# A change to a kernel

A Trainium2 kernel in raw Bass. Each change is traced through the code before it is run; then its result is given, and at the end why.

## The inputs

From the reference program:

~~~python
kernel_name = 'mk_xattn_ffn_d2_seqx_r4_4f4fe9'
~~~

The reference program's inputs, by name, type and shape:

~~~text
x: float32 [16, 256, 256]
ctx_1024: float32 [16, 256, 256]
L0_xattn_Wk: float32 [256, 256]
L0_xattn_Wv: float32 [256, 256]
L0_xattn_bv: float32 [256]
L0_xattn_Wq: float32 [256, 256]
L0_xattn_bq: float32 [256]
L0_xattn_Wo: float32 [256, 256]
L0_xattn_bo: float32 [256]
L0_ffn_ln_g: float32 [256]
L0_ffn_ln_b: float32 [256]
L0_ffn_wq: float32 [256, 256]
L0_ffn_wk: float32 [256, 256]
L0_ffn_wv: float32 [256, 256]
L0_ffn_wo: float32 [256, 256]
L0_ffn_gate_w: float32 [8, 256]
L0_ffn_w1: float32 [8, 256, 1024]
L0_ffn_b1: float32 [8, 1024]
L0_ffn_w2: float32 [8, 1024, 256]
L0_ffn_b2: float32 [8, 256]
L1_xattn_Wq: float32 [256, 256]
L1_xattn_bq: float32 [256]
L1_xattn_Wk: float32 [256, 256]
L1_xattn_bk: float32 [256]
L1_xattn_Wv: float32 [256, 256]
L1_xattn_bv: float32 [256]
L1_ffn_wq: float32 [256, 256]
L1_ffn_bq: float32 [256]
L1_ffn_wk: float32 [256, 256]
L1_ffn_bk: float32 [256]
L1_ffn_wv: float32 [256, 256]
L1_ffn_bv: float32 [256]
L1_ffn_wo: float32 [256, 256]
L1_ffn_bo: float32 [256]
L1_ffn_ln1_g: float32 [256]
L1_ffn_ln1_b: float32 [256]
L1_ffn_ln2_g: float32 [256]
L1_ffn_ln2_b: float32 [256]
L1_ffn_wr: float32 [256, 8]
L1_ffn_w1: float32 [8, 256, 1024]
L1_ffn_b1: float32 [8, 1024]
L1_ffn_w2: float32 [8, 1024, 256]
L1_ffn_b2: float32 [8, 256]
~~~

## The kernel

This version passes the check below. Parts that the changes do not touch are left out, as marked.

~~~python
from contextlib import ExitStack
from itertools import product as product_of
import concourse.bass as bass
from concourse import mybir
F32 = mybir.dt.float32
F32R = mybir.dt.float32r
I32 = mybir.dt.int32
ALU = mybir.AluOpType
ACT = mybir.ActivationFunctionType
AX = mybir.AxisListType.X
P = 128
EPS = 1e-5
SLOT = 32
PARTS = 3
MROW = PARTS * SLOT
C_MASK = {8: 0, 16: 4}
C_SEL, C_HALF, C_EPS, C_FIRST, C_BASE, C_TRI, C_IDENT, C_ALL = 8, 12, 16, 20, 28, 36, 164, 292
def now(eng, value):
    eng.compute_val(value)
    return value
# ... lines 21 to 24 left out
class Events:
    def __init__(self, sem, names):
        self.sem, self.names, self.done = sem, names.split(), []
    def start(self, eng):
        eng.sem_inc(self.sem, 1)
    def before(self, rnd):
        return rnd * len(self.names) + 1
    def at(self, rnd, name):
        return rnd * len(self.names) + self.names.index(name) + 2
    def tick(self, name):
        assert self.names[len(self.done) % len(self.names)] == name, (self.names, self.done, name)
        self.done.append(name)
        return self.sem, 1
class Heads:
    def __init__(self, name, width, D, sem):
        self.width = width
        self.nh = SLOT // width
        self.slots = D // SLOT
        self.pairs = self.nh // 2
        self.units = 2 * self.pairs
        self.heads = D // width
        self.groups = self.heads // 4
        self.scale = float(width) ** -0.5
# ... lines 48 to 52 left out
        self.rows = sem(f"{name}_rows")
        self.st = sem(f"{name}_st")
# ... lines 55 to 97 stand in the diff
    DC, FC = D // P, FD // P
    assert S == 2 * P and DC == 2 and FC == 8 and B % NE == 0
# ... lines 100 to 102 left out
    tok_d = scratch["tokens"].rearrange("(b t p) d -> b p t d", p=P, t=2)
    w1_d = a["L0_ffn_w1"].rearrange("e (c p) f -> e p c f", p=P)
    w2_d = a["L0_ffn_w2"].rearrange("e (f p) d -> e p f d", p=P)
    with ExitStack() as stack:
        def sb(name, shape, dt=F32):
            return stack.enter_context(nc.sbuf_tensor(name, shape, dt))
        def tile(name, dt=F32):
            return sb(name, [P, 2, D], dt)
        MA, WA, MC, WvC = tile("MA"), tile("WA"), tile("MC"), tile("WvC")
# ... lines 112 to 118 stand in the diff
        bqbk = sb("bqbk", [P, 1])
        X0, CX, XB, X1, X1c, Yc, X2, X3, XF, N, Y, YB = (
            tile(n) for n in ("X0", "CX", "XB", "X1", "X1c", "Yc", "X2", "X3", "XF", "N", "Y", "YB"))
        nT, cxT, qT, PR, pT, cT, AOT, XFT, H2, RES = (
            tile(n) for n in ("nT", "cxT", "qT", "PR", "pT", "cT", "AOT", "XFT", "H2", "RES"))
        AO = {8: tile("AO0"), 16: tile("AO1")}
        zT, prT, H2T, XP, YD = pT, AOT, XFT, XF, X2
        QH, QL, KH, KL = (t[:, :, :].bitcast(F32R) for t in (PR, cT, qT, AOT))
        diag = sb("diag", [P, 2, P])
        bn, mv = sb("bn", [P, 2, 6]), sb("mv", [P, 2, 2])
        uw, rr = sb("uw", [P, 4]), sb("rr", [P, 4])
        st = sb("st", [P, 20])
        W1, W2, B2 = sb("W1", [P, DC, FD]), sb("W2", [P, FC, D]), sb("B2", [P, 1, D])
        HT = sb("HT", [P, FC, 2 * P])
        KS = HT[:, :, :].rearrange("p (c g) t -> p c g t", c=DC)
        KSs = HT
        QS = {8: sb("QS0", [P, 8, D], F32R), 16: sb("QS1", [P, 8, D], F32R)}
        KM = {8: sb("KM0", [P, 8, 4, D], F32R), 16: sb("KM1", [P, 8, 2, D], F32R)}
        MX, MH, MT = sb("MX", [P, 2, 2, 4]), sb("MH", [P, 2, 2, 4], F32R), sb("MT", [P, 2, 2, P])
        PT = sb("PT", [P, 8, 2, D])
        VA = {w: sb(f"VA{w}", [P, 2, D // w * (w + 1) + SLOT - w - 1]) for w in (8, 16)}
# ... lines 140 to 152 stand in the diff
        s_load, s_zero, s_cst, s_setpe, s_set = (sem(n) for n in ("s_load", "s_zero", "s_cst", "s_setpe", "s_set"))
        s_x, s_cxA, s_cxC, s_w, s_store = (sem(n) for n in ("s_x", "s_cxA", "s_cxC", "s_w", "s_store"))
        s_stack = {(s, w): sem(f"s_stack_{w}{s}") for s in "BD" for w in "kq"}
        STACKED = 16 * PARTS * 4
        h0, h1 = Heads("h0", 8, D, sem), Heads("h1", 16, D, sem)
        pe = {"A": Events(sem("pe_A"), "nT cxT qT s pT cT o"),
              "B1": Events(sem("pe_B1"), "nT k q v"), "HB": Events(sem("pe_HB"), "os0 os1 os2 os3"),
# ... lines 160 to 166 stand in the diff
               "C": Events(sem("dve_C"), "bn mv uw n cxT c0 c max mxs mxc nb z rs diag pT x"),
               "D1": Events(sem("dve_D1"), "bn mv uw y n kl ql v"), "HD": Events(sem("dve_HD"), "rh0 os0 rh1 os1"),
# ... lines 169 to 175 stand in the diff
        def wait(eng, table, part, rnd, name):
            eng.wait_ge(table[part].sem, table[part].at(rnd, name))
# ... lines 178 to 192 left out
        def _(sp):
# ... lines 194 to 202 left out
            def ready(table, part, rnd, name):
                value = now(sp, table[part].at(rnd, name))
                sp.wait_ge(s_cst, 1)
                sp.wait_ge(table[part].sem, value)
# ... lines 207 to 216 left out
            sp.sem_inc(s_store, 16)
            def stacks(part, s, width, b):
                for w, name, parts, heads_, rests_ in (("k", "kl", (0, 0, 1), KH, KL), ("q", "ql", (0, 1, 0), QH, QL)):
# ... lines 220 to 222 left out
                    for k, rest in enumerate(parts):
                        for g in range(4):
                            src = (rests_ if rest else heads_)[g * SLOT:(g + 1) * SLOT, :, :].bitcast(F32)
# ... lines 226 to 233 stand in the diff
                else:
                    ready(pe, "A", b, "cT")
                    load_cx(1, s_cxA)
                    ready(dve, "A", b, "n")
# ... lines 238 to 259 stand in the diff
                    load_cx(nb, s_cxA)
                    load_x(nb)
# ... lines 262 to 283 stand in the diff
            def ready(sem_, value):
                wait_first(g, (s_cst, 1), sem_, value)
# ... lines 286 to 292 left out
            def power(part, b):
                ready(dve[part].sem, dve[part].at(b, "uw"))
                g.tensor_tensor(rr[:, :], uw[:, :], cst[:, C_HALF:C_HALF + 4], ALU.pow).then_inc(*pool[part].tick("r"))
            g.wait_ge(s_load, NLOAD)
            g.wait_ge(s_set, NSET)
            for events in pool.values():
# ... lines 299 to 316 stand in the diff
                g.tensor_copy(X1c[:, :, :], X1[:, :, :]).then_inc(*pool["HB"].tick("x1"))
# ... lines 318 to 362 stand in the diff
            t.wait_ge(s_load, NLOAD)
            t.wait_ge(s_cst, 2)
            def turn(b, src):
                for c in range(2):
                    for r in range(2):
                        i = t.transpose(halves(b)[:, c, r * P:(r + 1) * P], src[:, r, c * P:(c + 1) * P], ident)
                return i
            def product(b, lhsT, rhs, m=2, last=True):
                for o in range(m):
# ... lines 372 to 378 stand in the diff
            turn(4, raw["WkC"]).then_inc(s_setpe, 1)
            product(5, raw["WqA"], raw["WkA"]).then_inc(s_setpe, 1)
            t.wait_ge(s_set, 4)
            product(6, raw["WvA"], nT).then_inc(s_setpe, 1)
# ... lines 383 to 391 stand in the diff
            i.then_inc(s_setpe, 1)
            for c in range(2):
                i = mm(bank[2][:, 0:D], col("L0_xattn_bv", c).broadcast_to([P, P]), nT[:, c, :], start=c == 0, stop=c == 1)
# ... lines 395 to 398 left out
            t.wait_ge(s_set, NSET)
            for events in pe.values():
                events.start(t)
            def heads(part, before, s, h, b):
# ... lines 403 to 447 left out
                for q in range(h.groups // 2):
                    half, r = divmod(q, 2)
                    if q == 0:
                        t.wait_ge(h.os, base["group"] + h.groups)
                    if q >= 2:
                        wait(t, dve, part, b, f"os{q - 2}")
                    for k in range(4):
                        x = t.transpose(bank[q % 2][:, k * P:(k + 1) * P], OS[:, 4 * half + k, r * P:(r + 1) * P], ident)
                    x.then_inc(*pe[part].tick(f"os{q}"))
                    if q == h.groups // 2 - 1:
# ... lines 458 to 469 stand in the diff
                t.wait_ge(s_cxA, b * 16 + 16)
                turn(7, CX).then_inc(*E.tick("cxT"))
                yield
                wait(t, act, "A", b, "nT")
                product(6, MA, nT).then_inc(*E.tick("qT"))
                yield
                wait(t, act, "A", b, "qT")
                wait(t, dve, "A", b, "cxT")
                product(7, qT, cxT).then_inc(*E.tick("s"))
                yield
                wait(t, act, "A", b, "exp")
                turn(6, PR).then_inc(*E.tick("pT"))
                yield
                wait(t, dve, "A", b, "pT")
                product(7, CX, pT).then_inc(*E.tick("cT"))
                yield
# ... lines 486 to 491 stand in the diff
                yield
                wait(t, act, "B1", b, "zT")
                product(7, wB["wk"], zT).then_inc(*E.tick("k"))
                product(6, wB["wq"], zT).then_inc(*E.tick("q"))
# ... lines 496 to 503 stand in the diff
                if isinstance(b, int) and b == 0:
                    wait(t, dve, "B1", 1, "v")
                else:
                    wait(t, dve, "D2", b - 1, "lg")
                turn(6, AO[8]).then_inc(*E.tick("aoT"))
                yield
                wait(t, dve, "B2", b, "aoT")
                product(7, AOT, wB["wo"]).then_inc(*E.tick("wo"))
                yield
                wait(t, dve, "B2", b, "xf")
                turn(6, XF).then_inc(*E.tick("xfT"))
                yield
                wait(t, dve, "B2", b, "xfT")
                t.wait_ge(s_w, b * 48 + 48)
                for k in range(4):
# ... lines 519 to 530 stand in the diff
                turn(6, N).then_inc(*E.tick("nT"))
                t.wait_ge(s_cxC, b * 16 + 16)
                turn(7, CX).then_inc(*E.tick("cxT"))
                yield
                wait(t, act, "C", b, "nT")
                product(6, MC, nT).then_inc(*E.tick("qT"))
                yield
                wait(t, pool, "C", b, "prT")
                wait(t, dve, "C", b, "cxT")
# ... lines 540 to 548 left out
                wait(t, dve, "C", b, "pT")
                for o in range(2):
                    for c in range(2):
                        mm(halves(6)[:, o, :], CX[:, c, o * P:(o + 1) * P], pT[:, c, :], start=c == 0, stop=False)
                    for r in range(2):
                        x = mm(halves(6)[:, o, r * P:(r + 1) * P], N[:, r, o * P:(o + 1) * P], diag[:, r, :], start=False, stop=r == 1)
                x.then_inc(*E.tick("cT"))
                yield
# ... lines 557 to 562 stand in the diff
                yield
                wait(t, act, "D1", b, "zT")
                product(6, wD["wk"], zT).then_inc(*E.tick("k"))
                product(7, wD["wq"], zT).then_inc(*E.tick("q"))
# ... lines 567 to 574 stand in the diff
                if last:
                    wait(t, dve, "D1", b, "v")
                else:
                    wait(t, dve, "B1", b + 2, "v")
                turn(6, AO[16]).then_inc(*E.tick("aoT"))
                yield
                wait(t, dve, "D2", b, "aoT")
# ... lines 582 to 589 stand in the diff
                    for c in range(2):
# ... lines 591 to 597 stand in the diff
            v.wait_ge(s_cst, 2)
            for w in VA:
                v.memset(VA[w][:, :, 0:D // w * (w + 1)].rearrange("p k (h d) -> p k h d", d=w + 1)[:, :, :, w:w + 1], 1.0)
                nh = SLOT // w
# ... lines 602 to 608 stand in the diff
                v.tensor_copy(dst[:, :, :], halves(b)).then_inc(s_set, 1)
            for n, (dst, b) in enumerate(((MA, 5), (WA, 6), (MC, 7))):
# ... lines 611 to 617 stand in the diff
            v.tensor_tensor(rowA[:, 0, :], bank[2][:, 0:D], rowA[:, 0, :], ALU.add).then_inc(s_set, 1)
            v.wait_ge(s_setpe, 11)
            v.tensor_copy(rowu[:, 0, :], bank[3][:, 0:D]).then_inc(s_set, 1)
            v.wait_ge(s_set, NSET)
# ... lines 622 to 639 left out
            def take(part, bnk, dst, b, name):
                wait(v, pe, part, b, name)
                v.tensor_copy(dst[:, :, :], halves(bnk)).then_inc(*dve[part].tick(name))
# ... lines 643 to 661 left out
            def heads(part, h, b):
                E, Q = dve[part], QS[h.width]
                base = {n: now(v, b * k) for n, k in dict(scored=h.slots * h.units, slot=h.slots).items()}
                for i, p in product_of(range(h.slots + 3), range(h.pairs)):
                    if i < h.slots:
                        for u in range(2 * p, 2 * p + 2):
                            r, pair = divmod(u, h.pairs)
                            n = i * h.units + u
                            v.wait_ge(h.scored, base["scored"] + (n + 1))
                            v.tensor_reduce(MX[:, i % 2, r, 2 * pair:2 * pair + 2], halves(n % 2), AX, ALU.max).then_inc(h.maxed, 1)
                    if 1 <= i <= h.slots and p == 0:
                        v.wait_ge(h.turned, base["slot"] + i)
                        v.tensor_copy(Q[MROW:P, i - 1, :], bank[5][MROW:P, 0:D]).then_inc(h.rows, 1)
                    if i < h.slots and p == h.pairs - 1:
                        v.wait_ge(h.maxed, base["scored"] + (i + 1) * h.units)
                        v.tensor_scalar(MH[:, i % 2, :, 0:h.nh], MX[:, i % 2, :, 0:h.nh], -1.0, None, ALU.mult).then_inc(h.negated, 1)
                        v.wait_ge(h.negated, base["slot"] + (i + 1))
                        if i >= 2:
                            v.wait_ge(h.turned, base["slot"] + (i - 1))
                        v.tensor_copy(MT[:, i % 2, :, MROW:MROW + h.nh], MH[:, i % 2, :, 0:h.nh].bitcast(F32))
                        v.scalar_tensor_tensor(MT[:, i % 2, :, MROW + 4:MROW + 4 + h.nh], MX[:, i % 2, :, 0:h.nh], -1.0,
                                               MH[:, i % 2, :, 0:h.nh].bitcast(F32), ALU.mult, ALU.subtract).then_inc(h.parted, 1)
                    yield
                per = 16 * h.width
                for q in range(h.groups // 2):
                    half, r = divmod(q, 2)
                    ps = bank[q % 2][:, :].rearrange("p (g j d) -> p g j d", g=4, j=4)
                    wait(v, pe, part, b, f"os{q}")
                    v.reciprocal(rh[:, q, :, :], ps[:, :, :, h.width]).then_inc(*E.tick(f"rh{q}"))
                    wait(v, dve, part, b, f"rh{q}")
                    v.tensor_tensor(AO[h.width][:, r, half * per:(half + 1) * per].rearrange("p (g j d) -> p g j d", g=4, j=4), ps[:, :, :, 0:h.width],
                                    rh[:, q, :, :].unsqueeze(3).broadcast_to([P, 4, 4, h.width]), ALU.mult).then_inc(*E.tick(f"os{q}"))
                    yield
            def lin1(b):
                E = dve["A"]
                v.wait_ge(s_x, b * 16 + 16)
                moments("A", X0, b)
# ... lines 699 to 704 stand in the diff
                wait(v, pe, "A", b, "s")
                v.tensor_reduce(st[:, 0:2], halves(7), AX, ALU.max).then_inc(*E.tick("max"))
                wait(v, dve, "A", b, "max")
                v.tensor_scalar(st[:, 2:4], st[:, 0:2], -float(D) ** -0.5, None, ALU.mult).then_inc(*E.tick("nb"))
                yield
                take("A", 6, pT, b, "pT")
                v.reciprocal(st[:, 6:8], st[:, 4:6]).then_inc(*E.tick("rs"))
                yield
                yield
                wait(v, pe, "A", b, "o")
                wait(v, pool, "A", b, "xb")
                wait(v, dve, "A", b, "rs")
                for r in range(2):
                    x = v.scalar_tensor_tensor(X1[:, r, :], halves(6)[:, r, :], st[:, 6 + r:7 + r], XB[:, r, :], ALU.mult, ALU.add)
# ... lines 719 to 722 left out
                E = dve["B1"]
                wait(v, pool, "B1", b, "r")
# ... lines 725 to 735 stand in the diff
                take("B2", 6, AOT, b, "aoT")
                yield
                wait(v, pe, "B2", b, "wo")
                wait(v, pool, "HB", b, "y")
                v.tensor_tensor(XF[:, :, :], halves(7), Yc[:, :, :], ALU.add).then_inc(*E.tick("xf"))
# ... lines 741 to 748 stand in the diff
                wait(v, dve, "B2", b, "x")
                moments("C", X2, b)
                yield
# ... lines 752 to 757 stand in the diff
                for r in range(2):
                    x = v.tensor_tensor_reduce(out=PR[:, r, :], in0=N[:, r, :], in1=rowu[:, 0, :], scale=1.0, scalar=0.0,
                                               op0=ALU.mult, op1=ALU.add, accum_out=st[:, 10 + r:11 + r])
                x.then_inc(*E.tick("c0"))
                wait(v, dve, "C", b, "c0")
                v.tensor_scalar(st[:, 10:12], st[:, 10:12], bqbk[:, 0:1], None, ALU.add).then_inc(*E.tick("c"))
                yield
                wait(v, pe, "C", b, "s")
                v.tensor_reduce(st[:, 0:2], halves(6), AX, ALU.max).then_inc(*E.tick("max"))
# ... lines 767 to 792 left out
                E = dve["D1"]
                wait(v, pool, "D1", b, "r")
# ... lines 795 to 805 stand in the diff
                take("D2", 6, AOT, b, "aoT")
                yield
                wait(v, pe, "D2", b, "wo")
                wait(v, pool, "D1", b, "yb")
                v.tensor_tensor(XP[:, :, :], halves(7), YB[:, :, :], ALU.add).then_inc(*E.tick("xp"))
                wait(v, dve, "D2", b, "xp")
                moments("D2", XP, b)
                yield
# ... lines 814 to 825 stand in the diff
            for events in act.values():
                events.start(s_)
            def take(part, bnk, dst, b, name, tick=None):
                wait(s_, pe, part, b, name)
                s_.activation(dst[:, :, :], halves(bnk), ACT.Copy).then_inc(*act[part].tick(tick or name))
            def take_cols(part, bnk, dst, b, name, tick, scale=None, bias=None):
                wait(s_, pe, part, b, name)
                for c in range(2):
# ... lines 834 to 845 stand in the diff
                    s_.wait_ge(h.pv, base["group"] + (grp + 1))
                    s_.activation(OS[:, grp, :], bank[4][:, 0:D], ACT.Copy).then_inc(h.os, 1)
                for i, p in product_of(range(h.slots + 3), range(h.pairs)):
                    for j in range(2 * p, 2 * p + 2) if 2 <= i <= h.slots + 1 else ():
                        n = (i - 2) * h.nh + j
                        s_.wait_ge(h.st, base["head"] + (n + 1))
                        if n >= 8:
                            s_.wait_ge(h.pv, base["group"] + (n // 4 - 1))
                        s_.activation(PT[:, n % 8, :, :], halves(2 + n % 2), ACT.Exp, scale=h.scale).then_inc(h.exp, 1)
                    if i >= 3 and p == h.pairs - 1 and (i - 2) * h.nh % 4 == 0:
                        outputs((i - 2) * h.nh // 4 - 1)
                    yield
# ... lines 858 to 864 stand in the diff
                yield
                wait(s_, dve, "A", b, "nb")
                for r in range(2):
                    x = s_.activation(PR[:, r, :], halves(7)[:, r, :], ACT.Exp, bias=st[:, 2 + r:3 + r], scale=float(D) ** -0.5, accum_out=st[:, 4 + r:5 + r])
                x.then_inc(*act["A"].tick("exp"))
                yield
# ... lines 871 to 898 stand in the diff
                yield
                wait(s_, dve, "C", b, "nb")
                for r in range(2):
                    x = s_.activation(PR[:, r, :], halves(6)[:, r, :], ACT.Exp, bias=st[:, 2 + r:3 + r], accum_out=st[:, 4 + r:5 + r])
                x.then_inc(*act["C"].tick("exp"))
                for r in range(2):
                    x = s_.activation(st[:, 8 + r:9 + r], bank[7][:, r:r + 1], ACT.Exp, bias=st[:, 2 + r:3 + r])
                x.then_inc(*act["C"].tick("pn"))
                yield
# ... lines 908 to 926 stand in the diff
    NE, _, FD = a["L1_ffn_w1"].shape
    NT, DC, FC = T // P, D // P, FD // P
# ... lines 929 to 936 left out
    tok_d = scratch["tokens"].rearrange("(n p) d -> n p d", p=P)
# ... lines 938 to 941 left out
    with ExitStack() as stack:
        def sb(name, shape, dt=F32):
            return stack.enter_context(nc.sbuf_tensor(name, shape, dt))
# ... lines 945 to 955 left out
        b1rows, b1T = sb("b1rows2", [NE * FC, P]), sb("b1T2", [P, NE, FC])
# ... lines 957 to 977 left out
        def _(sp):
# ... lines 979 to 989 left out
            with sp.Fori(0, NE // 2) as k:
# ... lines 991 to 993 left out
                nxt = [now(sp, (k * 2 + 2 + i) % NE) for i in range(2)]
# ... lines 995 to 1017 left out
        def _(g):
# ... lines 1019 to 1036 left out
        def _(t):
            mm = t.matmul
# ... lines 1039 to 1078 left out
        def _(s_):
# ... lines 1080 to 1092 left out
        def _(v):
# ... lines 1094 to 1185 left out
def program(nc, a, out):
    B, S, D = a["x"].shape
    T, NE = B * S, a["L1_ffn_w1"].shape[0]
    CAP = -(-T // 4)
    scratch = {n: nc.dram_tensor(f"{n}_dram", (r, D), F32, kind="Internal").ap()
               for n, r in (("residual", T), ("tokens", T), ("slots", NE * CAP), ("outputs", NE * CAP))}
    with ExitStack() as stack:
        def sem(name):
            return stack.enter_context(nc.semaphore(name))
        cst_t = stack.enter_context(nc.sbuf_tensor("cst", [P, C_ALL], F32))
        ones_t = stack.enter_context(nc.sbuf_tensor("ones", [P, P], F32))
        logits = stack.enter_context(nc.sbuf_tensor("logits", [P, T // P, NE], F32))
        bank = [stack.enter_context(nc.psum_tensor(f"bank{i}", [P, 512], F32)) for i in range(8)]
        ident, ones = cst_t[:, C_IDENT:C_IDENT + P], ones_t[:, :]
# ... lines 1200 to 1217 left out
def kernel(**inputs):
# ... lines 1219 to 1225 left out
    B, S, _ = named["x"].shape
# ... lines 1227 to 1234 left out
~~~

## The check

Each version is built for the chip and then run in the instruction-level simulator with its race detector on. The run must end, and the outputs must be finite and agree with the reference within bounds. A version can fail by a data race, a semaphore race, a deadlock, NaN or inf, wrong values, a read of memory that it has not written, or a refusal by the build. The simulator fills memory that was never written with NaN and refuses most reads of bytes that still belong to an earlier tile.

## Change 1, to the kernel above

~~~diff
--- before.py
+++ after.py
@@ -55,43 +55,46 @@
         self.exp = sem(f"{name}_exp")
         self.pv = sem(f"{name}_pv")
         self.os = sem(f"{name}_os")
-def weave(main, side, n_main, n_side):
-    done, early = 0, n_side - MASKS if n_side > MASKS else 0
+def chain(*threads):
+    for thread in threads:
+        yield from thread
+def steps(thread, n):
+    for _ in range(n):
+        next(thread)
+def weave(main, side, n_main, n_side, tail):
+    done = 0
     for i in range(n_main):
         next(main)
-        while done < early and done * (n_main - TAIL[n_main]) < (i + 1) * early:
-            next(side)
-            done += 1
-        if done >= early and i >= n_main - MASKS and done < n_side:
+        while done < n_side and done * (n_main - tail) < (i + 1) * n_side:
             next(side)
             done += 1
     for _ in range(done, n_side):
         next(side)
-    assert next(main, None) is None and next(side, None) is None
-def chain(*threads):
-    for thread in threads:
-        yield from thread
-LIN1, LIN2, POST, HEADS_B, HEADS_D = 12, 19, 5, 26, 13
-MASKS, TAIL = 2, {HEADS_B: 4, HEADS_D: 3}
-def schedule(fori, n, lin1, lin2, post, heads_b, heads_d):
-    def first_half(r, b=True, p=True, l=True, last=False):
-        side = chain(*([post(r - 2, r >= n if isinstance(r, int) else False)] if p else []), *([lin2(r - 1, not last)] if l else []))
-        weave(heads_b(r) if b else iter(()), side, HEADS_B if b else 0, POST * p + LIN2 * l)
-    def second_half(r, d=True, l=True):
-        weave(heads_d(r - 1) if d else iter(()), lin1(r + 1) if l else iter(()), HEADS_D * d, LIN1 * l)
-    second_half(-1, d=False)
-    first_half(0, p=False, l=False)
-    second_half(0, d=False)
-    first_half(1, p=False)
-    second_half(1)
+def idle(n):
+    return iter([0] * n)
+LIN1, LIN2, POST, HEADS_B, HEADS_D = 12, 18, 5, 26, 13
+def schedule(fori, n, lin1, lin2, post, heads_b, heads_d, masks_b, masks_d):
+    def round_(r, b=True, p=True, l=True, d=True, ahead=True, last=False):
+        nxt = lin1(r + 1) if ahead else iter(())
+        side = post(r - 2, last) if p else iter(())
+        steps(side, 3 if p else 0)
+        if b:
+            masks_b(r)
+        side = chain(side, lin2(r - 1, ahead) if l else iter(()), (next(nxt) for _ in range(2 * ahead)))
+        weave(heads_b(r) if b else iter(()), side, HEADS_B * b, (POST - 3) * p + LIN2 * l + 2 * ahead, TAIL_B)
+        steps(nxt, 2 * ahead)
+        if d:
+            masks_d(r - 1)
+        weave(heads_d(r - 1) if d else iter(()), nxt, HEADS_D * d, (LIN1 - 4) * ahead, TAIL_D)
+    round_(-1, b=False, p=False, l=False, d=False)
+    round_(0, p=False, l=False, d=False)
+    round_(1, p=False)
     with fori(2, n - 1) as r:
-        first_half(r)
-        second_half(r)
-    first_half(n - 1, last=True)
-    second_half(n - 1, l=False)
-    first_half(n, b=False, last=True)
-    second_half(n, l=False)
-    first_half(n + 1, b=False, l=False)
+        round_(r)
+    round_(n - 1, ahead=False)
+    round_(n, b=False, ahead=False, last=True)
+    round_(n + 1, b=False, l=False, d=False, ahead=False, last=True)
+TAIL_B, TAIL_D = 2, 3
 def layers(nc, a, scratch, sem, ident, ones, cst, logits, bank):
     B, S, D = a["x"].shape
     NE, _, FD = a["L0_ffn_w1"].shape
@@ -112,7 +115,7 @@
         wB = {n: tile(f"wB_{n}") for n in ("wq", "wk", "wv", "wo")}
         wD = {n: tile(f"wD_{n}") for n in ("wq", "wk", "wv", "wo")}
         wr = sb("wr", [P, DC, NE])
-        cols, b1T = sb("cols", [P, 20]), sb("b1T", [P, B, FC])
+        cols, b1T = sb("cols", [P, 24]), sb("b1T", [P, B, FC])
         rowA, rowbvC, rowu, rowbvD, rowboD, rowg2, rowb2 = (
             sb(n, [P, 1, D]) for n in ("rowA", "rowbvC", "rowu", "rowbvD", "rowboD", "rowg2", "rowb2"))
         qkbias = sb("qkbias", [P, 4])
@@ -140,13 +143,15 @@
         OS = sb("OS", [P, 8, D])
         rh = sb("rh", [P, 4, 4, 4])
         raw = {n: PT[:, i, :, :] for i, n in enumerate(("WqA", "WkA", "WvA", "WoA", "WqC", "WkC"))}
-        vecs, b1rows = OS[0:20, 0, 0:P], OS[:, 1, 0:P]
+        vecs, b1rows = OS[0:24, 0, 0:P], OS[:, 1, 0:P]
         def halves(b):
             return bank[b][:, :].rearrange("p (c t) -> p c t", c=2)
         def row(t):
             return t[:, :, :].broadcast_to([P, 2, D])
         COLS = ["L0_xattn_bv", "L0_xattn_bq", "L0_ffn_ln_g", "L0_ffn_ln_b", "L1_xattn_bq", "L1_xattn_bk",
-                "L1_ffn_bq", "L1_ffn_bk", "L1_ffn_ln1_g", "L1_ffn_ln1_b"]
+                "L1_ffn_bq", "L1_ffn_bk", "L1_ffn_ln1_g", "L1_ffn_ln1_b",
+                "L1_ffn_ln2_g", "L1_ffn_ln2_b"]
+        NV = 2 * len(COLS)
         def col(name, c):
             i = 2 * COLS.index(name) + c
             return cols[:, i:i + 1]
@@ -160,7 +165,7 @@
               "B2": Events(sem("pe_B2"), "aoT wo xfT f0 f1 f2 f3 y"),
               "C": Events(sem("pe_C"), "nT cxT qT self s pT cT o"),
               "D1": Events(sem("pe_D1"), "nT k q v"), "HD": Events(sem("pe_HD"), "os0 os1"),
-              "D2": Events(sem("pe_D2"), "aoT wo h2T lg")}
+              "D2": Events(sem("pe_D2"), "aoT wo nT lg")}
         dve = {"A": Events(sem("dve_A"), "bn mv uw n cxT max nb pT rs x"),
                "B1": Events(sem("dve_B1"), "bn mv uw y n kl ql v"), "HB": Events(sem("dve_HB"), "rh0 os0 rh1 os1 rh2 os2 rh3 os3"),
                "B2": Events(sem("dve_B2"), "aoT xf xfT x"),
@@ -169,7 +174,7 @@
                "D2": Events(sem("dve_D2"), "aoT xp bn mv uw n h2T lg")}
         pool = {"A": Events(sem("pool_A"), "r xb"), "B1": Events(sem("pool_B1"), "r"), "HB": Events(sem("pool_HB"), "x1 y"),
                 "B2": Events(sem("pool_B2"), "xb"), "C": Events(sem("pool_C"), "r xb prT"), "D1": Events(sem("pool_D1"), "r yb"),
-                "D2": Events(sem("pool_D2"), "r res g h2")}
+                "D2": Events(sem("pool_D2"), "r g h2 res")}
         act = {"A": Events(sem("act_A"), "nT qT exp cT"), "B1": Events(sem("act_B1"), "zT kh qh mask0 mask1"),
                "B2": Events(sem("act_B2"), "f0 f1 f2 f3"), "C": Events(sem("act_C"), "nT qT exp pn cT"),
                "D1": Events(sem("act_D1"), "zT kh qh mask0 mask1")}
@@ -226,8 +231,7 @@
                             sp.dma_start(dst[k * SLOT:(k + 1) * SLOT, :, g, :].bitcast(F32), src).then_inc(s_stack[s, w], 16)
             def lin1(b):
                 first = isinstance(b, int) and b == 0
-                for _ in range(6):
-                    yield
+                yield from idle(6)
                 if not first:
                     ready(pe, "A", b, "cT")
                     load_cx(now(sp, b - 1), s_cxC)
@@ -238,22 +242,19 @@
                     ready(pool, "A", b, "xb")
                     load_x(1)
                 yield
-                yield
+                yield from idle(3)
                 stacks("B1", "B", 8, b)
                 yield
-                for _ in range(3):
-                    yield
+                yield
             def lin2(b, more):
-                for _ in range(8):
-                    yield
+                yield from idle(6)
                 if not (isinstance(b, int) and b == B - 1):
                     nb = now(sp, b + 1)
                     ready(pe, "B2", b, "y")
                     ready(pool, "B2", b, "xb")
                     load_w(nb)
                 yield
-                for _ in range(4):
-                    yield
+                yield from idle(5)
                 ready(pe, "C", b, "cT")
                 if more:
                     nb = now(sp, b + 2)
@@ -262,22 +263,19 @@
                 elif b == B - 2:
                     load_cx(B - 1, s_cxC)
                 yield
-                yield
+                yield from idle(3)
                 stacks("D1", "D", 16, b)
                 yield
-                for _ in range(3):
-                    yield
+                yield
             def post(b, last):
-                yield
-                yield
+                yield from idle(2)
+                ready(pool, "D2", b, "h2")
+                sp.dma_start(tok_d[now(sp, b)], H2[:, :, :]).then_inc(s_store, 16)
                 ready(pool, "D2", b, "res")
                 sp.dma_start(res_d[now(sp, b)], RES[:, :, :]).then_inc(s_store, 16)
-                ready(pool, "D2", b, "h2")
-                sp.dma_start(tok_d[now(sp, b)], H2[:, :, :]).then_inc(s_store, 16)
-                yield
-                yield
-                yield
-            schedule(sp.Fori, B, lin1, lin2, post, lambda b: iter([0] * HEADS_B), lambda b: iter([0] * HEADS_D))
+                yield
+                yield from idle(2)
+            schedule(sp.Fori, B, lin1, lin2, post, lambda b: idle(HEADS_B), lambda b: idle(HEADS_D), lambda b: None, lambda b: None)
             sp.wait_ge(s_store, 16 + B * 32)
         @block.gpsimd
         def _(g):
@@ -299,18 +297,16 @@
                 events.start(g)
             def lin1(b):
                 power("A", b)
+                yield
                 ready(dve["A"].sem, dve["A"].at(b, "n"))
                 g.tensor_tensor(XB[:, :, :], X0[:, :, :], row(rowA), ALU.add).then_inc(*pool["A"].tick("xb"))
                 yield
-                for _ in range(5):
-                    yield
+                yield from idle(5)
                 power("B1", b)
                 yield
-                for _ in range(5):
-                    yield
+                yield from idle(4)
             def heads_b(b):
-                for _ in range(HEADS_B - 1):
-                    yield
+                yield from idle(HEADS_B - 1)
                 if not (isinstance(b, int) and b == 0):
                     ready(dve["B2"].sem, dve["B2"].at(b - 1, "x"))
                 ready(dve["B1"].sem, dve["B1"].at(b, "n"))
@@ -318,45 +314,42 @@
                 g.tensor_copy(Yc[:, :, :], Y[:, :, :]).then_inc(*pool["HB"].tick("y"))
                 yield
             def lin2(b, more):
-                for _ in range(3):
-                    yield
+                yield from idle(3)
                 ready(s_w, b * 48 + 48)
                 ready(pool["HB"].sem, pool["HB"].at(b, "x1"))
                 ready(pool["D2"].sem, pool["D2"].before(b))
                 g.tensor_tensor(XB[:, :, :], X1c[:, :, :], row(B2), ALU.add).then_inc(*pool["B2"].tick("xb"))
-                for _ in range(4):
-                    yield
+                yield
+                yield from idle(2)
                 power("C", b)
                 yield
                 ready(dve["C"].sem, dve["C"].at(b, "n"))
                 g.tensor_tensor(XB[:, :, :], X2[:, :, :], row(rowbvC), ALU.add).then_inc(*pool["C"].tick("xb"))
                 yield
+                yield
                 ready(act["C"].sem, act["C"].at(b, "qT"))
                 g.tensor_tensor(prT[:, :, :], qT[:, :, :], nT[:, :, :], ALU.mult).then_inc(*pool["C"].tick("prT"))
                 yield
-                for _ in range(3):
-                    yield
+                yield from idle(3)
                 power("D1", b)
                 yield
                 ready(dve["D1"].sem, dve["D1"].at(b, "y"))
                 g.tensor_tensor(YB[:, :, :], YD[:, :, :], row(rowboD), ALU.add).then_inc(*pool["D1"].tick("yb"))
                 yield
-                for _ in range(4):
-                    yield
+                yield from idle(3)
             def post(b, last):
                 yield
                 power("D2", b)
                 yield
                 ready(s_store, 16 + b * 32)
-                g.tensor_tensor(RES[:, :, :], X3[:, :, :], XP[:, :, :], ALU.add).then_inc(*pool["D2"].tick("res"))
                 ready(dve["D2"].sem, dve["D2"].at(b, "n"))
                 g.tensor_tensor(XB[:, :, :], N[:, :, :], row(rowg2), ALU.mult).then_inc(*pool["D2"].tick("g"))
                 ready(pool["D2"].sem, pool["D2"].at(b, "g"))
                 g.tensor_tensor(H2[:, :, :], XB[:, :, :], row(rowb2), ALU.add).then_inc(*pool["D2"].tick("h2"))
-                yield
-                yield
-                yield
-            schedule(g.Fori, B, lin1, lin2, post, heads_b, lambda b: iter([0] * HEADS_D))
+                g.tensor_tensor(RES[:, :, :], X3[:, :, :], XP[:, :, :], ALU.add).then_inc(*pool["D2"].tick("res"))
+                yield
+                yield from idle(2)
+            schedule(g.Fori, B, lin1, lin2, post, heads_b, lambda b: idle(HEADS_D), lambda b: None, lambda b: None)
         @block.tensor
         def _(t):
             mm = t.matmul
@@ -372,7 +365,7 @@
                     for c in range(2):
                         i = mm(halves(b)[:, o, :], lhsT[:, c, o * P:(o + 1) * P], rhs[:, c, :], start=c == 0, stop=last and c == 1)
                 return i
-            t.transpose(bank[0][:, 0:20], vecs, ident[0:20, 0:20])
+            t.transpose(bank[0][:, 0:NV], vecs, ident[0:NV, 0:NV])
             t.transpose(bank[1][:, 0:P], b1rows, ident).then_inc(s_setpe, 1)
             turn(2, raw["WoA"]).then_inc(s_setpe, 1)
             turn(3, raw["WqC"]).then_inc(s_setpe, 1)
@@ -383,9 +376,9 @@
             product(7, qT, cxT).then_inc(s_setpe, 1)
             for o in range(2):
                 for c in range(2):
-                    mm(bank[0][:, 4 + o:5 + o], raw["WkA"][:, c, o * P:(o + 1) * P], col("L0_xattn_bq", c), start=c == 0, stop=c == 1)
+                    mm(bank[0][:, NV + o:NV + 1 + o], raw["WkA"][:, c, o * P:(o + 1) * P], col("L0_xattn_bq", c), start=c == 0, stop=c == 1)
                 for c in range(2):
-                    i = mm(bank[0][:, 6 + o:7 + o], cxT[:, c, o * P:(o + 1) * P], col("L1_xattn_bq", c), start=c == 0, stop=c == 1)
+                    i = mm(bank[0][:, NV + 2 + o:NV + 3 + o], cxT[:, c, o * P:(o + 1) * P], col("L1_xattn_bq", c), start=c == 0, stop=c == 1)
             i.then_inc(s_setpe, 1)
             for c in range(2):
                 i = mm(bank[1][:, 0:1], col("L1_xattn_bq", c).broadcast_to([P, P]), col("L1_xattn_bk", c), start=c == 0, stop=c == 1)
@@ -458,12 +451,12 @@
                         wait(t, dve, part, b, f"os{q}")
                     yield
             def lin1(b):
+                yield from idle(2)
                 if isinstance(b, int) and b < 2:
                     if b:
                         wait(t, dve, "B1", 0, "v")
                 else:
                     wait(t, dve, "D1", b - 2, "v")
-                yield
                 E = pe["A"]
                 wait(t, dve, "A", b, "n")
                 turn(6, N).then_inc(*E.tick("nT"))
@@ -486,6 +479,7 @@
                 wait(t, act, "A", b, "cT")
                 product(6, cT, WA).then_inc(*E.tick("o"))
                 yield
+                yield
                 E = pe["B1"]
                 wait(t, dve, "B1", b, "n")
                 turn(7, N).then_inc(*E.tick("nT"))
@@ -496,8 +490,6 @@
                 yield
                 wait(t, dve, "B1", b, "ql")
                 product(6, zT, wB["wv"]).then_inc(*E.tick("v"))
-                yield
-                yield
                 yield
             def lin2(b, more):
                 E = pe["B2"]
@@ -519,12 +511,16 @@
                     if k >= 2:
                         wait(t, act, "B2", b, f"f{k - 2}")
                     product(7 - k % 2, W1[:, :, 2 * k * P:], XFT).then_inc(*E.tick(f"f{k}"))
-                    yield
+                    if k % 2:
+                        yield
                 wait(t, act, "B2", b, "f3")
                 for r in range(2):
                     for f in range(FC):
                         x = mm(halves(7)[:, r, :], HT[:, f, r * P:(r + 1) * P], W2[:, f, :], start=f == 0, stop=f == FC - 1)
+                    if r == 0:
+                        yield
                 x.then_inc(*E.tick("y"))
+                yield
                 yield
                 E = pe["C"]
                 wait(t, dve, "C", b, "n")
@@ -557,6 +553,7 @@
                 wait(t, act, "C", b, "cT")
                 product(7, cT, WvC).then_inc(*E.tick("o"))
                 yield
+                yield
                 E = pe["D1"]
                 wait(t, dve, "D1", b, "n")
                 turn(6, N).then_inc(*E.tick("nT"))
@@ -567,8 +564,6 @@
                 yield
                 wait(t, dve, "D1", b, "ql")
                 product(7, zT, wD["wv"]).then_inc(*E.tick("v"))
-                yield
-                yield
                 yield
             def post(b, last):
                 E = pe["D2"]
@@ -582,8 +577,8 @@
                 product(7, AOT, wD["wo"]).then_inc(*E.tick("wo"))
                 yield
                 yield
-                wait(t, pool, "D2", b, "h2")
-                turn(6, H2).then_inc(*E.tick("h2T"))
+                wait(t, dve, "D2", b, "n")
+                turn(6, N).then_inc(*E.tick("nT"))
                 yield
                 wait(t, dve, "D2", b, "h2T")
                 for r in range(2):
@@ -591,7 +586,7 @@
                         x = mm(bank[7][:, r * NE:(r + 1) * NE], H2T[:, c, r * P:(r + 1) * P], wr[:, c, :], start=c == 0, stop=c == 1)
                 x.then_inc(*E.tick("lg"))
                 yield
-            schedule(t.Fori, B, lin1, lin2, post, lambda b: heads("HB", "B1", "B", h0, b), lambda b: heads("HD", "D1", "D", h1, b))
+            schedule(t.Fori, B, lin1, lin2, post, lambda b: heads("HB", "B1", "B", h0, b), lambda b: heads("HD", "D1", "D", h1, b), lambda b: None, lambda b: None)
         @block.vector
         def _(v):
             v.wait_ge(s_load, NLOAD)
@@ -602,7 +597,7 @@
                 for slot in range(8):
                     v.tensor_copy(KM[w][MROW:P, slot, :, :], cst[MROW:P, C_SEL:C_SEL + nh].unsqueeze(2).broadcast_to([SLOT, nh, D]))
             v.wait_ge(s_setpe, 1)
-            v.tensor_copy(cols[:, 0:20], bank[0][:, 0:20])
+            v.tensor_copy(cols[:, :], bank[0][:, 0:NV])
             v.tensor_copy(b1T[:, :, :].rearrange("p b f -> p (b f)"), bank[1][:, 0:P]).then_inc(s_set, 1)
             for n, (dst, b) in enumerate(((nT, 2), (qT, 3), (cxT, 4))):
                 v.wait_ge(s_setpe, 2 + n)
@@ -611,7 +606,7 @@
                 v.wait_ge(s_setpe, 5 + n)
                 v.tensor_copy(dst[:, :, :], halves(b)).then_inc(s_set, 1)
             v.wait_ge(s_setpe, 8)
-            v.tensor_copy(qkbias[:, :], bank[0][:, 4:8]).then_inc(s_set, 1)
+            v.tensor_copy(qkbias[:, :], bank[0][:, NV:NV + 4]).then_inc(s_set, 1)
             v.wait_ge(s_setpe, 9)
             v.tensor_copy(bqbk[:, :], bank[1][:, 0:1]).then_inc(s_set, 1)
             v.wait_ge(s_setpe, 10)
@@ -699,6 +694,7 @@
                 yield
                 wait(v, pool, "A", b, "r")
                 norm(N, X0, 0).then_inc(*E.tick("n"))
+                yield
                 take("A", 7, cxT, b, "cxT")
                 yield
                 yield
@@ -725,11 +721,10 @@
                 norm(Y, X1, 0).then_inc(*E.tick("y"))
                 norm(N, X1, 2).then_inc(*E.tick("n"))
                 yield
+                yield
                 rests("B1", b, 6, 7, False)
                 yield
                 values("B1", b, 8, 6, False)
-                yield
-                yield
                 yield
             def lin2(b, more):
                 E = dve["B2"]
@@ -741,8 +736,7 @@
                 yield
                 take("B2", 6, XFT, b, "xfT")
                 yield
-                for _ in range(4):
-                    yield
+                yield from idle(3)
                 wait(v, pe, "B2", b, "y")
                 wait(v, pool, "B2", b, "xb")
                 v.tensor_tensor(X2[:, :, :], halves(7), XB[:, :, :], ALU.add).then_inc(*E.tick("x"))
@@ -752,6 +746,7 @@
                 E = dve["C"]
                 wait(v, pool, "C", b, "r")
                 norm(N, X2, 0).then_inc(*E.tick("n"))
+                yield
                 take("C", 7, cxT, b, "cxT")
                 yield
                 wait(v, dve, "C", b, "n")
@@ -795,11 +790,10 @@
                 norm(YD, X3, 0).then_inc(*E.tick("y"))
                 norm(N, X3, 2).then_inc(*E.tick("n"))
                 yield
+                yield
                 rests("D1", b, 7, 6, True)
                 yield
                 values("D1", b, 16, 7, True)
-                yield
-                yield
                 yield
             def post(b, last):
                 E = dve["D2"]
@@ -814,12 +808,15 @@
                 wait(v, pool, "D2", b, "r")
                 norm(N, XP, 0).then_inc(*E.tick("n"))
                 yield
-                take("D2", 6, H2T, b, "h2T")
+                wait(v, pe, "D2", b, "nT")
+                for c in range(2):
+                    x = v.tensor_scalar(H2T[:, c, :], halves(6)[:, c, :], col("L1_ffn_ln2_g", c), col("L1_ffn_ln2_b", c), ALU.mult, ALU.add)
+                x.then_inc(*E.tick("h2T"))
                 yield
                 wait(v, pe, "D2", b, "lg")
                 v.tensor_copy(logits[:, bass.ts(b, 2), :], bank[7][:, 0:2 * NE].rearrange("p (t e) -> p t e", t=2)).then_inc(*E.tick("lg"))
                 yield
-            schedule(v.Fori, B, lin1, lin2, post, lambda b: heads("HB", h0, b), lambda b: heads("HD", h1, b))
+            schedule(v.Fori, B, lin1, lin2, post, lambda b: heads("HB", h0, b), lambda b: heads("HD", h1, b), lambda b: None, lambda b: None)
         @block.scalar
         def _(s_):
             s_.wait_ge(s_set, NSET)
@@ -834,12 +831,13 @@
                     kw = {} if scale is None else {"scale": col(scale, c)}
                     x = s_.activation(dst[:, c, :], halves(bnk)[:, c, :], ACT.Identity, bias=bias(c), **kw)
                 x.then_inc(*act[part].tick(tick))
-            def masks(part, s, w, b, half):
+            def masks(part, s, w, b):
                 s_.wait_ge(s_stack[s, "k"], b * STACKED + STACKED)
-                for j in range(SLOT // w):
-                    x = s_.activation(KM[w][0:MROW, 4 * half:4 * half + 4, j, :], KSs[0:MROW, 4 * half:4 * half + 4, :], ACT.Copy,
-                                      scale=cst[0:MROW, C_MASK[w] + j:C_MASK[w] + j + 1])
-                x.then_inc(*act[part].tick(f"mask{half}"))
+                for half in range(2):
+                    for j in range(SLOT // w):
+                        x = s_.activation(KM[w][0:MROW, 4 * half:4 * half + 4, j, :], KSs[0:MROW, 4 * half:4 * half + 4, :], ACT.Copy,
+                                          scale=cst[0:MROW, C_MASK[w] + j:C_MASK[w] + j + 1])
+                    x.then_inc(*act[part].tick(f"mask{half}"))
             def heads(n_steps, h, b):
                 base = {n: now(s_, b * k) for n, k in dict(head=h.heads, group=h.groups).items()}
                 def outputs(grp):
@@ -858,7 +856,7 @@
                 for _ in range(n_steps - (h.slots + 3) * h.pairs):
                     yield
             def lin1(b):
-                yield
+                yield from idle(2)
                 take("A", 6, nT, b, "nT")
                 yield
                 take_cols("A", 6, qT, b, "qT", "qT", bias=lambda c: qkbias[:, c:c + 1])
@@ -871,28 +869,24 @@
                 yield
                 take("A", 7, cT, b, "cT")
                 yield
-                yield
+                yield from idle(2)
                 take_cols("B1", 7, zT, b, "nT", "zT", "L0_ffn_ln_g", lambda c: col("L0_ffn_ln_b", c))
                 yield
                 take("B1", 7, KH, b, "k", "kh")
                 take("B1", 6, QH, b, "q", "qh")
                 yield
                 yield
-                masks("B1", "B", 8, b, 0)
-                yield
-                masks("B1", "B", 8, b, 1)
-                yield
             def lin2(b, more):
-                for _ in range(3):
-                    yield
+                yield from idle(3)
                 for k in range(4):
                     for f in (2 * k, 2 * k + 1):
                         if f % 2 == 0:
                             wait_first(s_, (s_set, NSET), pe["B2"].sem, pe["B2"].at(b, f"f{k}"))
                         x = s_.activation(HT[:, f, :], halves(7 - k % 2)[:, f % 2, :], ACT.Gelu, bias=b1T[:, bass.ts(b, 1), f])
                     x.then_inc(*act["B2"].tick(f"f{k}"))
-                    yield
-                yield
+                    if k % 2:
+                        yield
+                yield from idle(3)
                 take("C", 6, nT, b, "nT")
                 yield
                 take_cols("C", 6, qT, b, "qT", "qT", bias=lambda c: qkbias[:, 2 + c:3 + c])
@@ -908,19 +902,15 @@
                 yield
                 take("C", 6, cT, b, "cT")
                 yield
-                yield
+                yield from idle(2)
                 take_cols("D1", 6, zT, b, "nT", "zT", "L1_ffn_ln1_g", lambda c: col("L1_ffn_ln1_b", c))
                 yield
                 take_cols("D1", 6, KH, b, "k", "kh", bias=lambda c: col("L1_ffn_bk", c))
                 take_cols("D1", 7, QH, b, "q", "qh", bias=lambda c: col("L1_ffn_bq", c))
                 yield
                 yield
-                masks("D1", "D", 16, b, 0)
-                yield
-                masks("D1", "D", 16, b, 1)
-                yield
-            schedule(s_.Fori, B, lin1, lin2, lambda b, last: iter([0] * POST),
-                     lambda b: heads(HEADS_B, h0, b), lambda b: heads(HEADS_D, h1, b))
+            schedule(s_.Fori, B, lin1, lin2, lambda b, last: idle(POST), lambda b: heads(HEADS_B, h0, b), lambda b: heads(HEADS_D, h1, b),
+                     lambda b: masks("B1", "B", 8, b), lambda b: masks("D1", "D", 16, b))
 def experts(nc, a, out, scratch, sem, ident, ones, cst, logits, bank):
     B, S, D = a["x"].shape
     T = B * S
~~~

### Trace

1. The hunks in order.
   - `schedule`/`weave`: rounds replace half rounds. The first two steps of `lin1(r + 1)` join the `heads_b(r)` weave, two run between, eight run beside `heads_d(r - 1)`. Masks become calls.
   - `cols`, `vecs`, `COLS`: 20 becomes 24, with `NV`. Bank 0 bias columns move to 24:28.
   - Events: `pe["D2"]` gets `nT` for `h2T`. `pool["D2"]` becomes `r g h2 res`.
   - SP: idle counts; token store before residual store.
   - Pool: a new yield between `power("A", b)` and `xb`; D2 reordered; idle counts.
   - PE: `lin1` starts two steps late, FFN steps are regrouped, D2 transposes `N` into bank 6.
   - DVE: `cols` and `qkbias` copies; yields; `H2T` by `tensor_scalar` from bank 6.
   - ACT: `masks` merged and moved out of `lin1`/`lin2`; yields.

2. Setup columns. `t.transpose(bank[0][:, 0:NV], vecs, ident[0:NV, 0:NV])` writes 24 columns, and `v.tensor_copy(cols[:, :], bank[0][:, 0:NV])` takes 24. The bias products land in columns 24, 25 (first loop) and 26, 27 (second), and `qkbias` reads 24:28. Their `start` flags clear bits over the bank, not data, by the Trainium skill's PSUM page; each group ends before the next begins. The PE passes `t.wait_ge(s_set, 4)` before them, so the `cols` copy is over. The load loop for `vecs` and `NLOAD` are left out; nothing is concluded from them.

3. Step counts.
   - Pool `lin1`: 1 + 1 + 5 + 1 + 4 = 12.
   - Pool `lin2`: 3 + 1 + 2 + 1 + 1 + 1 + 1 + 3 + 1 + 1 + 3 = 18.
   - Pool `post`: 1 + 1 + 1 + 2 = 5, and PE `post` also 5.
   - `lin1` is consumed as 2 + 2 + 8 = 12. `side` is 2 + 18 + 2 = 22 in a middle round and 2 in round 0.

   These agree.

4. D2 path. DVE writes `N`, ticks `n`; PE `wait(t, dve, "D2", b, "n")`, `turn(6, N)`, tick `nT`; DVE waits for `nT` and applies `tensor_scalar` with two fp32 `[P, 1]` scalars, one PSUM input and an SBUF output, which is legal. `H2T` is `XFT`; its last PE readers, `f0..f3` of the previous `lin2`, precede `y`, on which DVE waited. Could `N` be overwritten before pool's `g` has read it? The next writer waits for pool `C` `r`, which pool issues after `ready(pool["D2"].sem, pool["D2"].at(b, "g"))`. Ordered. The result is `N*g + b`, the same quantity as before. Pool ticks `r`, `g`, `h2`, `res` match the list, and `before(b)` still uses four names.

5. Masks and `HT`. `KSs` is `HT`. `masks_b(r)` stands on ACT before the Gelu writes of `lin2(r - 1)`. `masks_d(r - 1)` stands after four ACT steps of `lin1(r + 1)`: idle, idle, `nT`, `qT`. Can the B1 stack of `r + 1` overwrite `HT` before `masks_d` reads it? The `stacks` source is `KH`/`KL` of `r + 1`, written from ACT's `kh` later in ACT order than `masks_d`. The exact wait is in left-out lines, but the data it carries comes after the masks. No fault is shown.

6. Loads. `lin2(r - 1)` on SP loads `cx` and `x` for `r + 1` after `C` `cT`, and DVE's `moments("A", X0, b)` waits for `s_x`. Chain order keeps `lin2` ahead of `lin1`, so no wait cycle appears. PE `lin1` waits for `D1` `v` of `b - 2 = r - 1` before reusing banks 6 and 7.

7. Pool order around `heads_b`. `heads_b(r)` idles for `HEADS_B - 1` = 25 steps and only at main step `i = 25` issues `g.tensor_copy(X1c[:, :, :], X1[:, :, :]).then_inc(*pool["HB"].tick("x1"))` and the `Yc` copy. `weave` runs with `tail = 2`, `n_main = 26`: the side advances while `done * 24 < (i + 1) * n_side`.
   - Middle round, `n_side = 22`: at `i = 23`, `done` reaches 22.
   - Round 0, `n_side = 2`: step one at `i = 0` (0 < 2), step two at `i = 12` (24 < 26).

   So both leading steps of `lin1(r + 1)` precede `i = 25`. On pool those are `power("A", b)` and the `xb` add. Before the change `lin1` ran wholly in `second_half`, after `heads_b`; `A xb` of `r + 1` then came behind the `X1` copy of `r`. Now `A xb` comes in front of it.

8. Does anything else order that copy against the next writer of `X1`? The writer is DVE's `v.scalar_tensor_tensor(X1[:, r, :], ...)` in `lin1(r + 1)`. Its waits are `wait(v, pe, "A", b, "o")`, `wait(v, pool, "A", b, "xb")`, `wait(v, dve, "A", b, "rs")`.
   - The pool wait is satisfied by an instruction earlier than the copy.
   - PE `o` depends on ACT `cT`, PE `cT`, DVE `pT` and the earlier `A` events. The printed `lin1` waits on PE and ACT name no pool `HB` event.
   - The other pool wait in DVE's `lin1` before this write is `A` `r`, again earlier than the copy.
   - The next pool tick after the copy is `power("B1", b)`, which waits for DVE's `uw`, computed from the new `X1`. It comes after the write.
   - The printed consumers of `HB` ticks are pool's own `B2` `xb` and DVE's `xf`, both in `lin2(r)`, one round later.
   - DVE's `heads` body waits on `h.scored`, `h.turned`, `pe` and its own events, none fed by pool.

   The `heads` lines of the PE are partly left out, but the diff does not alter them, and the passing order did not need an `HB` wait there because `A xb` gave it.

9. Consequence. Pool may still be reading `X1` of block `r` while DVE writes `X1` of block `r + 1`: a write after read on SBUF with no semaphore path, first in round 0 with blocks 0 and 1. In time the copy probably finishes first, since `o` is a long chain, so values would likely survive; the detector judges by ordering.

10. Is `Y` exposed as well? Its next writer follows `wait(v, pool, "B1", b, "r")`, and that tick comes after both copies in pool order. `Y` is covered; `X1` alone is not.

11. Weighing. No deadlock was found: pool's copy waits for `B2` `x` of `r - 1` and `B1` `n` of `r`, both issued without needing it. Operands are legal. The unordered `X1` access holds on every schedule from round 0. The forecast is a data race on `X1` between the pool copy and the DVE write, with a residual chance that left-out lines hold an ordering edge.

Verdict before the run: it fails with a data race (chance of passing: 12 in 100).

### Result

The version failed with a data race.

~~~text
RaceCondition: Single-core race (core 0)
WRITE(X1) without proper synchronization with prior op READ(X1) which is Pool instruction #20, but this WRITE is only synchronized with Pool instructions through #19.
Prior Instruction I-501 :  PL TensorCopy wait:S[dve_B1]>=6 out=[dt.float32@X1c_set:[[512, 128], [1, 512]]] in=[dt.float32@X1_set:[[512, 128], [1, 512]]]  update:S[pool_HB]++1
Current Instruction I-3925 : DVE TensorScalarPtr wait:S[dve_A]>=20 out=[dt.float32@X1_set:[[512, 128], [1, 256]]] in=[dt.float32@bank6_set:[[512, 128], [1, 256]], dt.float32@st_set+6:[[20, 128], [1, 1]], dt.float32@XB_set:[[512, 128], [1, 256]]] op0=AluOpType.mult reverse0=False op1=AluOpType.add reverse1=False apply_transpose=False is_tensor_scalar_addr=False is_scalar_tensor_tensor=True is_tensor_tensor_scan=False negate_second_output=False 
~~~

## Trying a fix

Steps 7 to 9: Pool #20 is the `X1c` copy, `pool_HB` `x1`; DVE's `X1` write knows Pool through #19. A wait for `x1` supplies the edge. Likewise unordered: `res` against `XF`, stack reads of `KL` against D2 `AOT`, of `KH` against A `qT`.

~~~diff
--- before.py
+++ after.py
@@ -710,4 +710,6 @@
                 wait(v, pe, "A", b, "o")
                 wait(v, pool, "A", b, "xb")
+                if not (isinstance(b, int) and b == 0):
+                    wait(v, pool, "HB", b - 1, "x1")
                 wait(v, dve, "A", b, "rs")
                 for r in range(2):
@@ -733,4 +735,5 @@
                 wait(v, pe, "B2", b, "wo")
                 wait(v, pool, "HB", b, "y")
+                v.wait_ge(pool["D2"].sem, pool["D2"].before(b))
                 v.tensor_tensor(XF[:, :, :], halves(7), Yc[:, :, :], ALU.add).then_inc(*E.tick("xf"))
                 yield
@@ -798,4 +801,6 @@
             def post(b, last):
                 E = dve["D2"]
+                if not last:
+                    v.wait_ge(s_stack["B", "k"], (b + 2) * STACKED + STACKED)
                 take("D2", 6, AOT, b, "aoT")
                 yield
@@ -860,4 +865,6 @@
                 take("A", 6, nT, b, "nT")
                 yield
+                if not (isinstance(b, int) and b < 2):
+                    s_.wait_ge(s_stack["D", "k"], (b - 2) * STACKED + STACKED)
                 take_cols("A", 6, qT, b, "qT", "qT", bias=lambda c: qkbias[:, c:c + 1])
                 yield
~~~

Each new wait precedes the overwriting instruction and names the last reader's completion: `x1`, all D2 ticks of earlier blocks, or the full 192 counts of a key stack. Every awaited producer is issued earlier in the round order and, in the printed lines, does not need the waiting instruction, so no cycle is expected. Block 0, blocks below 2 and the last posts are excluded where no predecessor exists. Left-out lines could still hide another unordered reuse. Chance of passing: 77 in 100.

The patched version passed the check.

The pass confirms that the `x1` wait cures the reported race, with a completion tick and no more order than the copy needs. The other three waits were not tested alone. That the stack reads are "Likewise unordered" leans on left-out lines and is only likely. It was not run on a chip.

## Why change 1 failed

The rule, from the message: a write must be synchronized with the earlier read. Before the change, `lin1(r + 1)` followed `heads_b(r)` on Pool, so DVE's wait for `A` `xb` covered the copy in front of it.

The Trainium skill's architecture page calls unsynced concurrent access a real hazard, so a chip is exposed too. Nothing enforces that the copy finishes first; not run.

The trace in hindsight. The forecast was right. Steps 7 and 8 decided it.

Step 7 is false in "at `i = 23`, `done` reaches 22": at i = 22, 21 * 24 = 504 < 23 * 22 = 506, so 22 is reached there. Step 8 is false in "The next pool tick after the copy is `power("B1", b)`": `HB` `y` stands between them, but its printed consumer, DVE's `xf`, comes a round later, so the conclusion is unchanged.

Step 5 looked only at `HT` before "No fault is shown": `KH` is `qT`, and ACT's `qT` write, the fourth step it lists, precedes the `s_stack` wait in `masks_d`, so the D1 stack's read is likely exposed (not run alone).

The trace also passed over `steps(side, 3 if p else 0)`, which puts D2's write of `AOT`, the tile of `KL`, in front of `heads_b(r)`; the B1 stack's read is likely exposed there too.

Step 4 missed that dropping PE's `h2` wait leaves, in the printed lines, `RES`'s read of `XP` (`XF`) unordered before `xf`. The patched version adds a wait for each of the three.

Steps 5 and 8 leaned partly on left-out lines; the result settles step 8's.

To carry over. When a schedule moves an instruction ahead of another on the same engine, or drops a wait, list every access that was ordered only through a tick behind it on that queue or through the dropped wait, and check that some chain of waits still orders it against each conflicting access.
